# A change to a kernel

A Trainium2 kernel in raw Bass. Each change is traced through the code before it is run; then its result is given, and at the end why.

## The inputs

From the reference program:

~~~python
kernel_name = 'mk_adaln_ffn_d1_seqx_r4_e3015e'
_drawn_inputs = setup_inputs
def setup_inputs(seed: int=0):
    np.random.seed(seed)
    _w = jnp.asarray
    def _rec_inputs():
        import jax
        import jax.numpy as jnp
        _rk = jax.random.key(seed)
        x = -7.109e-05 + 0.9999 * jax.random.normal(jax.random.fold_in(_rk, 1), (64, 64, 1024), jnp.float32)
        _lenS = 64 - jax.random.randint(jax.random.fold_in(_rk, 7), (64,), 0, max(1, 64 // 4) + 1, jnp.int32)
        _lenS2 = 64 - jax.random.randint(jax.random.fold_in(_rk, 8), (64,), 0, max(1, 64 // 4) + 1, jnp.int32)
        itok_B_0_15 = jax.random.randint(jax.random.fold_in(_rk, 11), (64,), 0, 16, jnp.int32)
        return (x, itok_B_0_15)
    x, itok_B_0_15 = _rec_inputs()
    def _L0_cond_setup():
        import jax, jax.numpy as jnp
        import numpy as np
        NUM_CONDITIONS = 16
        IN_CH = 64
        OUT_CH = 64
        B = 64
        T = 1024
        key = jax.random.key(seed)
        k_x, k_w, k_c = jax.random.split(key, 3)
        x = jax.random.normal(k_x, (B, IN_CH, T), dtype=jnp.float32)
        bound = float(np.sqrt(6.0 / IN_CH))
        weights = jax.random.uniform(k_w, (NUM_CONDITIONS, IN_CH, OUT_CH), dtype=jnp.float32, minval=-bound, maxval=bound)
        condition = jax.random.randint(k_c, (B,), 0, NUM_CONDITIONS, dtype=jnp.int64)
        return {'x': x, 'weights': weights, 'condition': condition}
    _L0_cond_all = _L0_cond_setup()
    _L0_cond_in = {k: v for k, v in _L0_cond_all.items() if k in ('weights',)}
    del _L0_cond_all
    def _L0_ffn_setup():
        import jax, jax.numpy as jnp
        import numpy as np
        B, S, D_IN, D_OUT = (2, 512, 1024, 1024)
        E, K, R = (8, 2, 16)
        SCALING = 32.0 / 16.0
        key = jax.random.key(seed)
        ks = jax.random.split(key, 6)
        x = jax.random.normal(ks[0], (B, S, D_IN), dtype=jnp.float32)
        gate_w = jax.random.normal(ks[1], (E, D_IN), dtype=jnp.float32) * 0.02
        base_w = jax.random.normal(ks[2], (D_OUT, D_IN), dtype=jnp.float32) * 0.02
        base_b = jax.random.normal(ks[3], (D_OUT,), dtype=jnp.float32) * 0.02
        lora_A = jax.random.normal(ks[4], (E, R, D_IN), dtype=jnp.float32) * 0.02
        lora_B = jax.random.normal(ks[5], (E, D_OUT, R), dtype=jnp.float32) * 0.02
        return {'x': x, 'gate_w': gate_w, 'base_w': base_w, 'base_b': base_b, 'lora_A': lora_A, 'lora_B': lora_B}
    _L0_ffn_all = _L0_ffn_setup()
    _L0_ffn_in = {k: v for k, v in _L0_ffn_all.items() if k in ('gate_w', 'base_w', 'base_b', 'lora_A', 'lora_B')}
    del _L0_ffn_all
    return {'x': x, 'itok_B_0_15': itok_B_0_15, 'L0_cond_weights': _L0_cond_in['weights'], 'L0_ffn_gate_w': _L0_ffn_in['gate_w'], 'L0_ffn_base_w': _L0_ffn_in['base_w'], 'L0_ffn_base_b': _L0_ffn_in['base_b'], 'L0_ffn_lora_A': _L0_ffn_in['lora_A'], 'L0_ffn_lora_B': _L0_ffn_in['lora_B']}
def setup_inputs(seed=0):
    import zlib
    import numpy as np
    out = dict(_drawn_inputs(seed))
    spreads = {}
    factors = {'L0_ffn_base_b': 4.057}
    for name, (base, spread) in spreads.items():
        noise = np.random.default_rng([zlib.crc32(name.encode()), seed]).standard_normal(out[name].shape)
        drawn = base * np.exp(spread * noise) if base else spread * noise
        out[name] = jnp.asarray(drawn.astype(out[name].dtype))
    for name, factor in factors.items():
        out[name] = (out[name] * factor).astype(out[name].dtype)
    return out
~~~

## The kernel

This version passes the check below.

~~~python
from contextlib import ExitStack
import concourse.bass as bass
from concourse import mybir
ALU = mybir.AluOpType
ACT = mybir.ActivationFunctionType
F32 = mybir.dt.float32
F32R = mybir.dt.float32r
I32 = mybir.dt.int32
U32 = mybir.dt.uint32
AX_X = mybir.AxisListType.X
P = 128
TOP_K = 2
SCALING = 32.0 / 16.0
def adaln_ffn_kernel(
    nc: bass.Bass,
    x: bass.AP,
    condition: bass.AP,
    cond_w: bass.AP,
    proj_w: bass.AP,
    lora_b: bass.AP,
    base_b: bass.AP,
    out: bass.AP,
):
    B, CH, T = x.shape
    O = out.shape[2]
    ER = lora_b.shape[0]
    N = proj_w.shape[1]
    NE = N - O - ER
    RANK = ER // NE
    KT = T // P
    CONDITIONS = cond_w.shape[1] // CH
    assert cond_w.shape[0] == P
    PAIRS = B * CH // P
    HALF_K = KT // 2
    SQ = 32
    QUARTERS = P // SQ
    TQ = T // QUARTERS
    assert 2 * CH == P and ER == P and T == 2 * 512 and PAIRS % 4 == 0 and O % 8 == 0
    BW = (N + 2) // 3 + (N + 2) // 3 % 2
    BANKS = [(0, BW), (BW, 2 * BW), (2 * BW, N)]
    TAIL = O - 2 * BW
    RANKS = (TAIL, TAIL + ER)
    GATES = (TAIL + ER, TAIL + ER + NE)
    x_pairs = x.rearrange("(n two) c t -> n (two c) t", two=2)
    w_blocks = proj_w.rearrange("(p k) n -> k p n", k=KT)
    out_pairs = out.rearrange("(n two) c o -> n (two c) o", two=2)
    with ExitStack() as ctx:
        def sb(name, shape, dt):
            return ctx.enter_context(nc.sbuf_tensor(name, shape, dt))
        def sem(name):
            return ctx.enter_context(nc.semaphore(name))
        w_raw = sb("w_raw", [P, KT, N], F32)
        w_hi = sb("w_hi", [P, KT, N], F32R)
        w_lo = sb("w_lo", [P, KT, N], F32R)
        lb_raw = sb("lb_raw", [P, O], F32)
        lb_hi = sb("lb_hi", [P, O], F32R)
        lb_lo = sb("lb_lo", [P, O], F32R)
        bias = sb("bias", [P, O], F32)
        cw = sb("cw", [P, cond_w.shape[1]], F32)
        cw_parts = sb("cw_parts", [P, 2, cond_w.shape[1]], F32R)
        cond_sb = sb("cond_sb", [1, B], I32)
        ident = sb("ident", [P, P], F32)
        earlier = sb("earlier", [P, NE, NE], F32)
        x_sb = sb("x_sb", [P, 4, T], F32)
        x_parts = sb("x_parts", [P, 2, T], F32R)
        w_pair = sb("w_pair", [P, 2, P], F32)
        w_sel = sb("w_sel", [P, 2, 2, P], F32R)
        y_moved = sb("y_moved", [P, QUARTERS, TQ], F32)
        y_turned = sb("y_turned", [P, QUARTERS, KT, SQ], F32)
        y_hi = sb("y_hi", [P, 2, KT, P], F32R)
        y_lo = sb("y_lo", [P, 2, KT, P], F32R)
        res = sb("res", [P, 4, O], F32)
        logits_sb = sb("logits_sb", [P, NE], F32)
        top = sb("top", [P, 1], F32)
        below = sb("below", [P, NE], F32)
        exps = sb("exps", [P, NE], F32)
        greater = sb("greater", [P, NE, NE], F32)
        ties = sb("ties", [P, NE, NE], F32)
        rank = sb("rank", [P, NE], F32)
        chosen = sb("chosen", [P, NE], F32)
        sum_exps = sb("sum_exps", [P, 1], F32)
        scale = sb("scale", [P, 1], F32)
        gate = sb("gate", [P, NE], F32)
        low = sb("low", [P, ER], F32)
        lowT_hi = sb("lowT_hi", [P, P], F32R)
        lowT_lo = sb("lowT_lo", [P, P], F32R)
        acc = ctx.enter_context(nc.psum_tensor("acc", [P, 2, 3, 512], F32))
        mixed = ctx.enter_context(nc.psum_tensor("mixed", [P, 2, 512], F32))
        cond_in = sem("cond_in")
        cw_in = sem("cw_in")
        w_in = [sem(f"w_in{k}") for k in range(KT)]
        lb_in = sem("lb_in")
        bias_in = sem("bias_in")
        w_hi_ready = sem("w_hi_ready")
        w_ready = sem("w_ready")
        lb_hi_ready = sem("lb_hi_ready")
        lb_ready = sem("lb_ready")
        w_zero = sem("w_zero")
        first_lower = sem("first_lower")
        first_upper = sem("first_upper")
        cw_hi_ready = sem("cw_hi_ready")
        cw_ready = sem("cw_ready")
        ident_zero = sem("ident_zero")
        consts_ready = sem("consts_ready")
        x_in = [sem(f"x_in{i}") for i in range(4)]
        stored = [sem(f"stored{i}") for i in range(4)]
        x_hi_ready = sem("x_hi_ready")
        x_split = sem("x_split")
        moved = sem("moved")
        turned = sem("turned")
        sel_ready = sem("sel_ready")
        mix_done = sem("mix_done")
        y_hi_ready = sem("y_hi_ready")
        y_ready = sem("y_ready")
        proj_done = sem("proj_done")
        logits_ready = sem("logits_ready")
        top_ready = sem("top_ready")
        below_ready = sem("below_ready")
        exp_ready = sem("exp_ready")
        compared = sem("compared")
        ties_ready = sem("ties_ready")
        ahead_ready = sem("ahead_ready")
        rank_ready = sem("rank_ready")
        chosen_ready = sem("chosen_ready")
        sum_exps_ready = sem("sum_exps_ready")
        scale_ready = sem("scale_ready")
        gate_ready = sem("gate_ready")
        low_ready = sem("low_ready")
        lowT_done = sem("lowT_done")
        lowT_hi_ready = sem("lowT_hi_ready")
        lowT_ready = sem("lowT_ready")
        lora_done = sem("lora_done")
        sum_ready = sem("sum_ready")
        res_ready = sem("res_ready")
        def turned_half(h):
            return y_turned[:, :, h * HALF_K:(h + 1) * HALF_K, :].rearrange("p g k m -> p k g m")
        block = ctx.enter_context(nc.Block())
        LOOPS = (PAIRS - 4) // 4
        @block.sync
        def _(sp):
            sp.dma_start(cond_sb[:, :], condition).then_inc(cond_in, 16)
            def load_x(j, c):
                sp.dma_start(x_sb[:, c % 4, :], x_pairs[4 * j + c]).then_inc(x_in[c % 4], 16)
            load_x(0, 0)
            for k in range(KT):
                sp.dma_start(w_raw[:, k, :], w_blocks[k]).then_inc(w_in[k], 16)
                if k == 0:
                    load_x(0, 1)
            load_x(0, 2)
            sp.dma_start(bias[:, :], base_b.partition_broadcast(P)).then_inc(bias_in, 16)
            sp.dma_start(lb_raw[:, :], lora_b).then_inc(lb_in, 16)
            load_x(0, 3)
            def store(j, c):
                sp.wait_ge(res_ready, 4 * j + c + 1)
                sp.dma_start(out_pairs[4 * j + c], res[:, c % 4, :]).then_inc(stored[c % 4], 16)
            with sp.Fori(0, (PAIRS - 4) // 4) as j:
                for u in range(4):
                    sp.wait_ge(sum_ready, 4 * j + u + 3)
                    load_x(j, u + 4)
                    store(j, u)
            for n in range(PAIRS - 4, PAIRS - 1):
                store(0, n)
            last = PAIRS - 1
            sp.wait_ge(res_ready, PAIRS)
            sp.dma_start(out_pairs[last, :, 0:BW], res[:, last % 4, 0:BW]).then_inc(stored[last % 4], 16)
            sp.dma_start(out_pairs[last, :, 2 * BW:O], res[:, last % 4, 2 * BW:O]).then_inc(stored[last % 4], 16)
            sp.wait_ge(res_ready, PAIRS + 1)
            sp.dma_start(out_pairs[last, :, BW:2 * BW], res[:, last % 4, BW:2 * BW]).then_inc(stored[last % 4], 16)
            for i in range(4):
                sp.wait_ge(stored[i], 16 * (PAIRS // 4 + (2 if i == last % 4 else 0)))
        @block.gpsimd
        def _(pool):
            nc.gpsimd.memset(w_pair[:, :, :], 0.0).then_inc(w_zero, 1)
            nc.gpsimd.memset(w_sel[:, :, :, :].bitcast(F32), 0.0).then_inc(w_zero, 1)
            nc.gpsimd.memset(ident[:, :], 0.0).then_inc(ident_zero, 1)
            nc.gpsimd.memset(earlier[:, :, :], 0.0).then_inc(ident_zero, 1)
            pool.wait_ge(ident_zero, 2)
            for e in range(1, NE):
                nc.gpsimd.memset(earlier[:, e, 0:e], 1.0).then_inc(consts_ready, 1)
            nc.gpsimd.affine_select(out=ident[:, :], in_=ident[:, :], compare_op=ALU.not_equal, fill=1.0, base=0,
                                    pattern=[[-1, P]], channel_multiplier=1).then_inc(consts_ready, 1)
            def select_first(c):
                cond = pool.value_load(cond_sb[0:1, 2 * c:2 * c + 1], min_val=0, max_val=CONDITIONS - 1)
                nc.gpsimd.tensor_copy(w_pair[0:CH, c, 0:CH], cw[0:CH, bass.ds(cond * CH, CH)]) \
                    .then_inc(first_lower, 1)
            def select(j, c):
                n = 4 * j + c
                if c == 2:
                    pool.wait_ge(cw_ready, 1)
                else:
                    pool.wait_ge(sum_ready, n)
                pool.wait_ge(mix_done, 2 * n - 2)
                for b in range(2):
                    if b == 1:
                        pool.wait_ge(sel_ready, 2 * n - 3)
                    half = slice(b * CH, (b + 1) * CH)
                    cond = pool.value_load(cond_sb[0:1, bass.ds(8 * j + 2 * c + b, 1)], min_val=0,
                                           max_val=CONDITIONS - 1)
                    nc.gpsimd.tensor_copy(w_sel[half, c % 2, :, half], cw_parts[half, :, bass.ds(cond * CH, CH)]) \
                        .then_inc(sel_ready, 1)
            def add_bias(j, c):
                n = 4 * j + c
                if c >= 4:
                    pool.wait_ge(stored[c % 4], 16 * (j + c // 4))
                pool.wait_ge(x_in[c % 4], 16 * (j + c // 4 + 1))
                pool.wait_ge(sel_ready, 2 * n - 2 if c >= 3 else 2)
                nc.gpsimd.tensor_tensor(res[:, c % 4, :], x_sb[:, c % 4, :], bias[:, :], ALU.add).then_inc(sum_ready, 1)
            pool.wait_ge(cond_in, 16)
            pool.wait_ge(cw_in, 16)
            pool.wait_ge(w_zero, 2)
            select_first(0)
            select_first(1)
            pool.wait_ge(cw_hi_ready, 1)
            pool.wait_ge(first_lower, 2)
            nc.gpsimd.tensor_tensor(cw_parts[:, 1, :], cw[:, :], cw_parts[:, 0, :].bitcast(F32), ALU.subtract) \
                .then_inc(cw_ready, 1)
            select(0, 2)
            pool.wait_ge(bias_in, 16)
            for n in range(3):
                add_bias(0, n)
            select(0, 3)
            add_bias(0, 3)
            with pool.Fori(0, (PAIRS - 4) // 4) as j:
                for u in (4, 5, 6, 7):
                    select(j, u)
                    add_bias(j, u)
        @block.scalar
        def _(act):
            act.dma_start(cw[:, :], cond_w).then_inc(cw_in, 16)
            def y_high(j, c, h):
                n = 4 * j + c
                if c >= 2:
                    act.wait_ge(proj_done, n - 1)
                    act.wait_ge(turned, 2 * (n - 2) + h + 1)
                    y = turned_half(h)
                else:
                    act.wait_ge(mix_done, 2 * n + h + 1)
                    y = mixed[:, h, :].rearrange("p (k m) -> p k m", m=P)
                high = y_hi[:, c % 2, h * HALF_K:(h + 1) * HALF_K, :]
                if c >= 2:
                    high = high.rearrange("p k (g m) -> p k g m", m=SQ)
                nc.scalar.copy(high, y).then_inc(y_hi_ready, 1)
            def move(j, c):
                n = 4 * j + c
                if c >= 3:
                    act.wait_ge(turned, 2 * (n - 3) + 2)
                for h in range(2):
                    act.wait_ge(mix_done, 2 * n + h + 1)
                    for q in (2 * h, 2 * h + 1):
                        for g in range(QUARTERS):
                            last = nc.scalar.copy(y_moved[q * SQ:(q + 1) * SQ, g, :],
                                                  mixed[g * SQ:(g + 1) * SQ, h, q % 2 * TQ:(q % 2 + 1) * TQ])
                    last.then_inc(moved, 1)
            def x_high(j, c):
                n = 4 * j + c
                act.wait_ge(x_in[c % 4], 16 * (j + c // 4 + 1))
                if c >= 3:
                    act.wait_ge(mix_done, 2 * n)
                nc.scalar.copy(x_parts[:, 0, :], x_sb[:, c % 4, :]).then_inc(x_hi_ready, 1)
            def gate_exp(j, c):
                act.wait_ge(below_ready, 4 * j + c + 1)
                nc.scalar.activation(exps[:, :], below[:, :], ACT.Exp).then_inc(exp_ready, 1)
            def lowT_high(j, c):
                act.wait_ge(lowT_done, 4 * j + c + 1)
                if c >= 1:
                    act.wait_ge(lora_done, 4 * j + c)
                nc.scalar.copy(lowT_hi[:, :], mixed[:, 0, 0:P]).then_inc(lowT_hi_ready, 1)
            def w_high(k):
                act.wait_ge(w_in[k], 16)
                nc.scalar.copy(w_hi[:, k, :], w_raw[:, k, :]).then_inc(w_hi_ready, 1)
            w_high(0)
            y_high(0, 0, 0)
            y_high(0, 0, 1)
            w_high(1)
            w_high(2)
            act.wait_ge(cw_in, 16)
            nc.scalar.copy(cw_parts[:, 0, :], cw[:, :]).then_inc(cw_hi_ready, 1)
            w_high(3)
            y_high(0, 1, 0)
            w_high(4)
            y_high(0, 1, 1)
            for k in range(5, KT):
                w_high(k)
            x_high(0, 2)
            act.wait_ge(lb_in, 16)
            nc.scalar.copy(lb_hi[:, :], lb_raw[:, :]).then_inc(lb_hi_ready, 1)
            def step(j, c, split=True, ahead=True):
                gate_exp(j, c - 1)
                if ahead:
                    move(j, c + 1)
                lowT_high(j, c - 1)
                if ahead:
                    y_high(j, c + 1, 0)
                    y_high(j, c + 1, 1)
                if split:
                    x_high(j, c + 2)
            step(0, 1)
            with act.Fori(0, LOOPS) as j:
                for u in (2, 3, 4, 5):
                    step(j, u)
            step(0, PAIRS - 2, split=False)
            step(0, PAIRS - 1, split=False, ahead=False)
            gate_exp(0, PAIRS - 1)
            lowT_high(0, PAIRS - 1)
        @block.vector
        def _(dve):
            def y_low(j, c, h):
                dve.wait_ge(y_hi_ready, 2 * (4 * j + c) + h + 1)
                ks = slice(h * HALF_K, (h + 1) * HALF_K)
                y = turned_half(h) if c >= 2 else mixed[:, h, :].rearrange("p (k m) -> p k m", m=P)
                high = y_hi[:, c % 2, ks, :].bitcast(F32)
                low_part = y_lo[:, c % 2, ks, :]
                if c >= 2:
                    high = high.rearrange("p k (g m) -> p k g m", m=SQ)
                    low_part = low_part.rearrange("p k (g m) -> p k g m", m=SQ)
                nc.vector.tensor_tensor(low_part, y, high, ALU.subtract).then_inc(y_ready, 1)
            def turn(j, c):
                dve.wait_ge(moved, 2 * (4 * j + c - 2) + 2)
                squares = y_moved[:, :, :].rearrange("p g (a k) -> p g k a", k=KT)
                for h in range(2):
                    ks = slice(h * HALF_K, (h + 1) * HALF_K)
                    nc.vector.transpose(y_turned[:, :, ks, :], squares[:, :, ks, :]).then_inc(turned, 1)
            def x_low(j, c):
                dve.wait_ge(x_hi_ready, 4 * j + c - 1)
                nc.vector.tensor_tensor(x_parts[:, 1, :], x_sb[:, c % 4, :], x_parts[:, 0, :].bitcast(F32),
                                        ALU.subtract).then_inc(x_split, 1)
            def gating(j, c):
                n = 4 * j + c + 1
                logits = logits_sb[:, :]
                here = logits.unsqueeze(2).broadcast_to([P, NE, NE])
                other = logits.unsqueeze(1).broadcast_to([P, NE, NE])
                dve.wait_ge(proj_done, n)
                nc.vector.tensor_copy(logits_sb[:, :], acc[:, c % 2, 2, GATES[0]:GATES[1]]).then_inc(logits_ready, 1)
                dve.wait_ge(logits_ready, n)
                nc.vector.reduce_max(top[:, :], logits, AX_X).then_inc(top_ready, 1)
                nc.vector.tensor_tensor(ties[:, :, :], other, here, ALU.is_equal).then_inc(compared, 1)
                dve.wait_ge(top_ready, n)
                nc.vector.tensor_scalar(below[:, :], logits, top[:, :], None, ALU.subtract).then_inc(below_ready, 1)
                nc.vector.tensor_tensor(greater[:, :, :], other, here, ALU.is_gt).then_inc(compared, 1)
                dve.wait_ge(compared, 2 * n)
                nc.vector.tensor_tensor(ties[:, :, :], ties[:, :, :], earlier[:, :, :], ALU.mult) \
                    .then_inc(ties_ready, 1)
                dve.wait_ge(ties_ready, n)
                nc.vector.tensor_tensor(greater[:, :, :], greater[:, :, :], ties[:, :, :], ALU.add) \
                    .then_inc(ahead_ready, 1)
                dve.wait_ge(ahead_ready, n)
                nc.vector.reduce_sum(rank[:, :], greater[:, :, :], AX_X).then_inc(rank_ready, 1)
                dve.wait_ge(rank_ready, n)
                dve.wait_ge(exp_ready, n)
                nc.vector.scalar_tensor_tensor(out=chosen[:, :], in0=rank[:, :], scalar=float(TOP_K), in1=exps[:, :],
                                               op0=ALU.is_lt, op1=ALU.mult).then_inc(chosen_ready, 1)
                dve.wait_ge(chosen_ready, n)
                nc.vector.reduce_sum(sum_exps[:, :], chosen[:, :], AX_X).then_inc(sum_exps_ready, 1)
                dve.wait_ge(sum_exps_ready, n)
                nc.vector.reciprocal(scale[:, :], sum_exps[:, :]).then_inc(scale_ready, 1)
                dve.wait_ge(scale_ready, n)
                nc.vector.tensor_scalar(gate[:, :], chosen[:, :], scale[:, :], SCALING, ALU.mult, ALU.mult) \
                    .then_inc(gate_ready, 1)
                dve.wait_ge(gate_ready, n)
                if c >= 1:
                    dve.wait_ge(lowT_done, n - 1)
                nc.vector.tensor_tensor(low[:, :].rearrange("p (e r) -> p e r", r=RANK),
                                        acc[:, c % 2, 2, RANKS[0]:RANKS[1]].rearrange("p (e r) -> p e r", r=RANK),
                                        gate[:, :].unsqueeze(2).broadcast_to([P, NE, RANK]), ALU.mult) \
                    .then_inc(low_ready, 1)
            def lowT_low(j, c):
                n = 4 * j + c + 1
                dve.wait_ge(lowT_hi_ready, n)
                nc.vector.tensor_tensor(lowT_lo[:, :], mixed[:, 0, 0:P], lowT_hi[:, :].bitcast(F32), ALU.subtract) \
                    .then_inc(lowT_ready, 1)
            def finish(j, c):
                n = 4 * j + c + 1
                dve.wait_ge(lora_done, n)
                dve.wait_ge(sum_ready, n)
                add_bank(c, slice(0, 2))
                add_bank(c, 2).then_inc(res_ready, 1)
            def add_bank(c, b):
                if type(b) is slice:
                    part = res[:, c % 4, 0:2 * BW].rearrange("p (b m) -> p b m", b=2)
                    return nc.vector.tensor_tensor(part, acc[:, c % 2, b, 0:BW], part, ALU.add)
                lo, hi = BANKS[b][0], min(BANKS[b][1], O)
                part = res[:, c % 4, lo:hi]
                return nc.vector.tensor_tensor(part, acc[:, c % 2, b, 0:hi - lo], part, ALU.add)
            def w_low(k):
                dve.wait_ge(w_hi_ready, k + 1)
                nc.vector.tensor_tensor(w_lo[:, k, :], w_raw[:, k, :], w_hi[:, k, :].bitcast(F32),
                                        ALU.subtract).then_inc(w_ready, 1)
            dve.wait_ge(cond_in, 16)
            dve.wait_ge(cw_in, 16)
            dve.wait_ge(w_zero, 2)
            for c in range(2):
                cond = dve.value_load(cond_sb[0:1, 2 * c + 1:2 * c + 2], min_val=0, max_val=CONDITIONS - 1)
                nc.vector.tensor_copy(w_pair[CH:P, c, CH:P], cw[CH:P, bass.ds(cond * CH, CH)]).then_inc(first_upper, 1)
            w_low(0)
            y_low(0, 0, 0)
            y_low(0, 0, 1)
            for k in range(1, 4):
                w_low(k)
            y_low(0, 1, 0)
            w_low(4)
            y_low(0, 1, 1)
            for k in range(5, KT):
                w_low(k)
            x_low(0, 2)
            dve.wait_ge(consts_ready, NE)
            def step(j, c, split=True, ahead=True):
                gating(j, c - 1)
                if c == 1:
                    dve.wait_ge(lb_hi_ready, 1)
                    nc.vector.tensor_tensor(lb_lo[:, :], lb_raw[:, :], lb_hi[:, :].bitcast(F32), ALU.subtract) \
                        .then_inc(lb_ready, 1)
                if ahead:
                    turn(j, c + 1)
                lowT_low(j, c - 1)
                if ahead:
                    y_low(j, c + 1, 0)
                    y_low(j, c + 1, 1)
                finish(j, c - 1)
                if split:
                    x_low(j, c + 2)
            step(0, 1)
            with dve.Fori(0, LOOPS) as j:
                for u in (2, 3, 4, 5):
                    step(j, u)
            step(0, PAIRS - 2, split=False)
            step(0, PAIRS - 1, split=False, ahead=False)
            gating(0, PAIRS - 1)
            lowT_low(0, PAIRS - 1)
            dve.wait_ge(lora_done, PAIRS)
            dve.wait_ge(sum_ready, PAIRS)
            add_bank(PAIRS - 1, 2)
            add_bank(PAIRS - 1, 0).then_inc(res_ready, 1)
            dve.wait_ge(lora_done, PAIRS + 1)
            add_bank(PAIRS - 1, 1).then_inc(res_ready, 1)
        @block.tensor
        def _(pe):
            PRODUCTS = [(y_hi, w_hi), (y_hi, w_lo), (y_lo, w_hi)]
            def project(c, k, b, product):
                y_part, w_part = PRODUCTS[product]
                lo, hi = BANKS[b]
                return nc.tensor.matmul(acc[:, c % 2, b, 0:hi - lo], y_part[:, c % 2, k, :], w_part[:, k, lo:hi],
                                        start=(k == 0 and product == 0), stop=(k == KT - 1 and product == 2))
            def mix_early(c, h):
                if h == 0:
                    pe.wait_ge(x_in[c], 16)
                    pe.wait_ge(first_lower, c + 1)
                    pe.wait_ge(first_upper, c + 1)
                x_blocks = x_sb[:, c, :].rearrange("p (m k) -> p k m", k=KT)
                for k in range(HALF_K):
                    last = nc.tensor.matmul(mixed[:, h, k * P:(k + 1) * P], x_blocks[:, h * HALF_K + k, :],
                                            w_pair[:, c, :], start=True, stop=True)
                last.then_inc(mix_done, 1)
            def mix(j, c):
                n = 4 * j + c
                pe.wait_ge(x_split, n - 1)
                pe.wait_ge(sel_ready, 2 * n - 2)
                if c >= 3:
                    pe.wait_ge(moved, 2 * (n - 2))
                    pe.wait_ge(lowT_ready, n - 2)
                for h in range(2):
                    for w_part, x_part in ((0, 0), (0, 1), (1, 0)):
                        last = nc.tensor.matmul(mixed[:, h, :], w_sel[:, c % 2, w_part, :],
                                                x_parts[:, x_part, h * 512:(h + 1) * 512],
                                                start=(w_part + x_part == 0), stop=(w_part == 1))
                    last.then_inc(mix_done, 1)
            def transpose_low(j, c):
                pe.wait_ge(low_ready, 4 * j + c + 1)
                nc.tensor.transpose(mixed[:, 0, 0:P], low[:, :], ident[:, :]).then_inc(lowT_done, 1)
            def experts(c, b):
                lo, hi = BANKS[b][0], min(BANKS[b][1], O)
                for low_part, lb_part in ((lowT_hi, lb_hi), (lowT_hi, lb_lo), (lowT_lo, lb_hi)):
                    last = nc.tensor.matmul(acc[:, c % 2, b, 0:hi - lo], low_part[:, :], lb_part[:, lo:hi],
                                            start=False, stop=(low_part is lowT_lo), skip_group_check=True)
                return last
            def first_step():
                for k in range(KT):
                    if k % HALF_K == 0:
                        pe.wait_ge(y_hi_ready, k // HALF_K + 1)
                    pe.wait_ge(w_hi_ready, k + 1)
                    for b in range(3):
                        project(0, k, b, 0)
                    pe.wait_ge(w_ready, k + 1)
                    for b in range(3):
                        project(0, k, b, 1)
                    if k % HALF_K == 0:
                        pe.wait_ge(y_ready, k // HALF_K + 1)
                    for b in range(3):
                        done = project(0, k, b, 2)
                    if k == 0:
                        mix_early(1, 0)
                        pe.wait_ge(y_ready, 2)
                        mix_early(1, 1)
                done.then_inc(proj_done, 1)
            def step(j, c):
                s = 4 * j + c
                if c >= 2:
                    mix(j, c + 1)
                if c >= 2:
                    pe.wait_ge(res_ready, s - 1)
                for k in range(KT):
                    if k % HALF_K == 0:
                        pe.wait_ge(y_ready, 2 * s + k // HALF_K + 1)
                    for product in range(3):
                        for b in range(3):
                            done = project(c, k, b, product)
                    if k == 1 and c == 1:
                        mix(j, c + 1)
                    if k == 3:
                        pe.wait_ge(moved, 2 * (s - 1) + 1)
                        transpose_low(j, c - 1)
                    if k == 5:
                        if c == 1:
                            pe.wait_ge(lb_ready, 1)
                        pe.wait_ge(lowT_ready, s)
                        for b in range(3):
                            last = experts(c - 1, b)
                        last.then_inc(lora_done, 1)
                done.then_inc(proj_done, 1)
            def last_step(c):
                pe.wait_ge(res_ready, c - 1)
                pe.wait_ge(y_ready, 2 * c + 2)
                for b in (2, 0, 1):
                    for k in range(KT):
                        for product in range(3):
                            done = project(c, k, b, product)
                        if b == 2 and k == 5:
                            transpose_low(0, c - 1)
                        if b == 1 and k == 0:
                            transpose_low(0, c)
                        if b == 1 and k == 4:
                            pe.wait_ge(lowT_ready, c + 1)
                            experts(c, 2)
                            experts(c, 0).then_inc(lora_done, 1)
                    if b == 2:
                        done.then_inc(proj_done, 1)
                        pe.wait_ge(lowT_ready, c)
                        for before in range(3):
                            last = experts(c - 1, before)
                        last.then_inc(lora_done, 1)
                    if b == 1:
                        experts(c, 1).then_inc(lora_done, 1)
            pe.wait_ge(consts_ready, NE)
            mix_early(0, 0)
            mix_early(0, 1)
            first_step()
            step(0, 1)
            with pe.Fori(0, LOOPS) as j:
                for u in (2, 3, 4, 5):
                    step(j, u)
            step(0, PAIRS - 2)
            last_step(PAIRS - 1)
def kernel(**inputs):
    import numpy as np
    import concourse.bacc as bacc
    from concourse.bass_utils import run_bass_kernel_spmd
    x = np.ascontiguousarray(inputs["x"])
    lora_a = np.asarray(inputs["L0_ffn_lora_A"])
    E, R, T = lora_a.shape
    base_w = np.asarray(inputs["L0_ffn_base_w"])
    cond_w = np.asarray(inputs["L0_cond_weights"])
    cond_cols = cond_w.transpose(1, 0, 2).reshape(cond_w.shape[1], -1)
    arrays = {
        "x": x,
        "condition": np.ascontiguousarray(inputs["itok_B_0_15"]).reshape(1, -1),
        "cond_w": np.ascontiguousarray(np.concatenate([cond_cols, cond_cols])),
        "proj_w": np.ascontiguousarray(np.concatenate(
            [base_w, lora_a.reshape(E * R, T), np.asarray(inputs["L0_ffn_gate_w"])]).T),
        "lora_b": np.ascontiguousarray(np.asarray(inputs["L0_ffn_lora_B"]).transpose(0, 2, 1)).reshape(E * R, -1),
        "base_b": np.ascontiguousarray(inputs["L0_ffn_base_b"]),
    }
    nc = bacc.Bacc("TRN2", target_bir_lowering=False, num_devices=1)
    args = [nc.dram_tensor(f"in_{name}", a.shape, mybir.dt.from_np(a.dtype), kind="ExternalInput").ap()
            for name, a in arrays.items()]
    shape = (x.shape[0], x.shape[1], base_w.shape[0])
    out = nc.dram_tensor("out", shape, mybir.dt.float32, kind="ExternalOutput").ap()
    adaln_ffn_kernel(nc, *args, out)
    r = run_bass_kernel_spmd(nc, [{f"in_{name}": a for name, a in arrays.items()}], core_ids=[0])
    return r.results[0]["out"]
~~~

## The check

Each version is built for the chip and then run in the instruction-level simulator with its race detector on. The run must end, and the outputs must be finite and agree with the reference within bounds. A version can fail by a data race, a semaphore race, a deadlock, NaN or inf, wrong values, a read of memory that it has not written, or a refusal by the build. The simulator fills memory that was never written with NaN and refuses most reads of bytes that still belong to an earlier tile.

## Change 1, to the kernel above

~~~diff
--- before.py
+++ after.py
@@ -155,7 +155,7 @@
                 sp.dma_start(out_pairs[4 * j + c], res[:, c % 4, :]).then_inc(stored[c % 4], 16)
             with sp.Fori(0, (PAIRS - 4) // 4) as j:
                 for u in range(4):
-                    sp.wait_ge(sum_ready, 4 * j + u + 3)
+                    sp.wait_ge(sum_ready, 4 * j + u + 1)
                     load_x(j, u + 4)
                     store(j, u)
             for n in range(PAIRS - 4, PAIRS - 1):
@@ -188,7 +188,7 @@
                 if c == 2:
                     pool.wait_ge(cw_ready, 1)
                 else:
-                    pool.wait_ge(sum_ready, n)
+                    pool.wait_ge(sum_ready, n - 2)
                 pool.wait_ge(mix_done, 2 * n - 2)
                 for b in range(2):
                     if b == 1:
@@ -199,11 +199,9 @@
                     nc.gpsimd.tensor_copy(w_sel[half, c % 2, :, half], cw_parts[half, :, bass.ds(cond * CH, CH)]) \
                         .then_inc(sel_ready, 1)
             def add_bias(j, c):
-                n = 4 * j + c
                 if c >= 4:
                     pool.wait_ge(stored[c % 4], 16 * (j + c // 4))
                 pool.wait_ge(x_in[c % 4], 16 * (j + c // 4 + 1))
-                pool.wait_ge(sel_ready, 2 * n - 2 if c >= 3 else 2)
                 nc.gpsimd.tensor_tensor(res[:, c % 4, :], x_sb[:, c % 4, :], bias[:, :], ALU.add).then_inc(sum_ready, 1)
             pool.wait_ge(cond_in, 16)
             pool.wait_ge(cw_in, 16)
@@ -216,14 +214,23 @@
                 .then_inc(cw_ready, 1)
             select(0, 2)
             pool.wait_ge(bias_in, 16)
-            for n in range(3):
-                add_bias(0, n)
-            select(0, 3)
-            add_bias(0, 3)
-            with pool.Fori(0, (PAIRS - 4) // 4) as j:
+            pool.wait_ge(w_ready, KT)
+            pool.wait_ge(sel_ready, 2)
+            add_bias(0, 0)
+            def step(j, c, ahead=True, beside_turn=True):
+                if ahead:
+                    select(j, c + 2)
+                    pool.wait_ge(sel_ready, 8 * j + 2 * c + 2)
+                if beside_turn:
+                    pool.wait_ge(moved, 8 * j + 2 * c)
+                add_bias(j, c)
+            for n in (1, 2, 3):
+                step(0, n)
+            with pool.Fori(0, (PAIRS - 8) // 4) as j:
                 for u in (4, 5, 6, 7):
-                    select(j, u)
-                    add_bias(j, u)
+                    step(j, u)
+            for n in range(PAIRS - 4, PAIRS):
+                step(0, n, ahead=(n + 2 < PAIRS), beside_turn=(n + 1 < PAIRS))
         @block.scalar
         def _(act):
             act.dma_start(cw[:, :], cond_w).then_inc(cw_in, 16)
~~~

### Trace

1. The hunks, in order.
- Hunk 1, SP loop: the wait before `load_x(j, u + 4)` drops from `sum_ready` ≥ 4j+u+3 to 4j+u+1. It touches `x_sb` slots and `x_in`.
- Hunk 2, `select`: `sum_ready` ≥ n becomes n−2. It touches `w_sel` and the Pool order.
- Hunk 3, `add_bias`: the `sel_ready` wait is removed.
- Hunk 4, Pool schedule: waits on `w_ready`, `sel_ready` and `moved` are added. `select` runs two pairs ahead of `add_bias`. The loop has (PAIRS−8)//4 trips and an unrolled tail. No memory or operand is new.

2. Numbers. PAIRS = 64·64/128 = 32, KT = 8, LOOPS = 7. The new Pool loop has 6 trips.
- `sum_ready` = n+1 after add_bias(n).
- `mix_done` = 2n+2 after mix(n).
- `sel_ready` = 2n−2 after select(n), n ≥ 2.
- `moved` = 2n−2 after move(n), n ≥ 2.
- `x_split` = n−1 after x_low(n), n ≥ 2.

3. New Pool order: select(2), the waits, add_bias(0). Step n is then select(n+2), `sel_ready` ≥ 2n+2, `moved` ≥ 2n, add_bias(n).
- Steps run for n = 1..3, for 4..27 in the loop (j = 0..5), and for 28..31 in the tail.
- `ahead` holds up to n = 29, which gives select(31). `beside_turn` holds up to n = 30.
- Totals are `sel_ready` 60, `sum_ready` 32, highest `moved` wait 60. ACT runs move(2)..move(31), which gives 60.
- In the tail, `stored[c % 4]` ≥ 16·(28//4) = 112 means seven stores of that slot, pairs 0, 4, .., 24 for slot 0. Those are the right ones.
- The highest condition index is 2·31+1 = 63, inside `cond_sb`.

4. Readers of `x_sb` slot n%4 that must finish before load_x(n+4) overwrites it: add_bias(n) on Pool; `mix_early` on PE for n = 0, 1; x_high(n) on ACT and x_low(n) on DVE for n ≥ 2. Does `sum_ready` ≥ n+1 cover them all?
- In the old code, ≥ n+3 meant add_bias(n+2), after select(n+2), which waits `mix_done` ≥ 2n+2. That is mix(n) complete.
- n = 0: add_bias(0) follows select(2), which waits `mix_done` ≥ 2, so both halves of mix_early(0) are complete.
- n = 1: add_bias(1) follows select(3), which waits `mix_done` ≥ 4, so mix_early(1) is complete.
- n = 2: select(4) waits `mix_done` ≥ 6, which is mix(2). That mix waited `x_split` ≥ 1, so x_low(2) and x_high(2) are complete.
- n = 27, the last SP trip (j = 6, u = 3, wait ≥ 28): select(29) waits `mix_done` ≥ 56, which is mix(27), behind `x_split` ≥ 26.
- add_bias(n) itself raises the semaphore on completion. `pool.wait_ge(mix_done, 2 * n - 2)` in `select` closes the question for every reload.

5. Can two increments meet one wait on a Pool semaphore? Consecutive Pool instructions are not a barrier between Q7 cores, per the Trainium skill page "GPSIMD Engine Reference".
- `sum_ready`: add_bias(n) follows select(n+2), which waits `sum_ready` ≥ (n+2)−2 = n, so add_bias(n−1) is complete. For n = 1, select(3) waits ≥ 1.
- `sel_ready`: the second copy waits 2n−3. The first copy of select(n+2) comes after `sel_ready` ≥ 2(n−1)+2 = 2n of the previous step, so select(n+1) is complete. For select(3), the new `pool.wait_ge(sel_ready, 2)` does this. The wait removed in hunk 3 is thus replaced.
- Tail steps 30 and 31 have `ahead` false, so no `sum_ready` wait stands directly before add_bias(30) or add_bias(31). These need a transitive check.

6. add_bias(30) waits `moved` ≥ 60, which is move(31). Move(31) waited `mix_done` from mix(31), and PE issues mix(31) at the start of step(30).
- mix(31) follows PE step 29's `res_ready` ≥ 28 (finish(27)), so it knows `sum_ready` ≥ 28.
- It also waits `lowT_ready` ≥ 29 (lowT_low(28) on DVE, after finish(27)), which again gives 28.
- It waits `sel_ready` ≥ 60, which is select(31), behind `sum_ready` ≥ 29, so add_bias(28) is complete.
- `stored[2]` ≥ 112 is store(26), which gives 27. `x_in[2]` ≥ 128 is load_x(30), behind `sum_ready` ≥ 27.
- No chain reaches `sum_ready` ≥ 30, so add_bias(29) is not known complete when add_bias(30) issues.

7. add_bias(31) waits only `stored[3]` ≥ 112 (store(27), `res_ready` ≥ 28) and `x_in[3]` ≥ 128 (`sum_ready` ≥ 28). The increments of add_bias(29), (30) and (31) therefore have no semaphore order among them.
- Waiters on those values are finish(29) at `sum_ready` ≥ 30, finish(30) at ≥ 31, and the DVE tail at ≥ 32.
- The old code kept every add_bias from pair 3 on ordered with `pool.wait_ge(sum_ready, n)` in `select`, through pair 31.
- The same GPSIMD page states that each core works its own 16 partitions in order and that an instruction completes when all eight cores are done. Each core finishes its share of add_bias(29) before its share of add_bias(30). All three are elementwise over all 128 partitions, so completion of 30 implies completion of 29.
- The increments are on one engine's queue, so value 30 cannot come from add_bias(30) alone. The code also chains same-engine increments elsewhere: `first_lower` from two Pool copies is waited at 1 by PE in `mix_early(0, 0)`. The closure rests on per-core order, and it is thinner than an explicit wait.

8. Deadlock? add_bias(n) needs move(n+1), in ACT step(n), which needs mix(n+1).
- mix(n+1) needs select(n+1), from Pool step n−1, plus `x_split` ≥ n, `moved` ≥ 2(n−1) and `lowT_ready` ≥ n−1.
- x_low(n+1) is in DVE step n−1, after finish(n−2), which needs `sum_ready` ≥ n−1, already given.
- x_high(n+1) needs load_x(n+1), behind `sum_ready` ≥ n−2 and, in SP order, store(n−4).
- move(n+1) follows gate_exp(n−1), which needs projection n−1. That needs `res_ready` ≥ n−2, an earlier pair.
- Start: `w_ready` ≥ 8 comes from the DVE prologue, which needs mix_early and the ACT copies. select(3) needs `mix_done` ≥ 4 from first_step. `moved` ≥ 2 needs mix(2), with `sel_ready` 2 and `x_split` 1, neither behind add_bias.
- Every chain that leads back to an add_bias reaches one of a lower pair, so no cycle forms.

9. `w_sel` slot c%2: select(n) overwrites what mix(n−2) read, and `mix_done` ≥ 2n−2 is exactly mix(n−2). `res` slot n%4: add_bias(n) waits for store(n−4) through `stored`. finish(n) waits `sum_ready` ≥ n+1 before it reads the slot. `bias_in` is still waited before add_bias(0).

10. Forecast. The riskiest new access is load_x(n+4) overwriting `x_sb` behind `sum_ready` ≥ n+1. It is closed by `pool.wait_ge(mix_done, 2 * n - 2)` in select(n+2), which now precedes add_bias(n). Counts match and no cycle exists. The remaining risk is the last three `sum_ready` increments, ordered only by the Pool queue, which could be reported as a semaphore race. The version is expected to pass.

Verdict before the run: it passes the check (chance of passing: 70 in 100).

### Result

The version passed the check. It also gave the right result on a Trainium2 chip.

## Why change 1 passed

A near version failed with a data race:

~~~text
RaceCondition: Serialization hazard (Pool instruction with Q7 core 0 reading SBUF partitions 64-79 then Pool instruction with Q7 core 4 reading SBUF partitions 64-79): the earlier instruction is Pool instruction #22 and engine Pool is only synchronized with Pool instructions through #21 when the current instruction issues; two Q7 cores both reading, or both writing, the same 16 SBUF partitions at the same time can corrupt data and hang the Pool engine (seen on trn2 hardware). Make the Pool engine wait for the earlier instruction's completion before it issues the current one.
Earlier instruction:
[cut]
~~~

From that version to this one:

~~~diff
--- before.py
+++ after.py
@@ -188,4 +188,6 @@
                 if c == 2:
                     pool.wait_ge(cw_ready, 1)
+                else:
+                    pool.wait_ge(sum_ready, n - 2)
                 pool.wait_ge(mix_done, 2 * n - 2)
                 for b in range(2):
@@ -214,8 +216,10 @@
             pool.wait_ge(bias_in, 16)
             pool.wait_ge(w_ready, KT)
+            pool.wait_ge(sel_ready, 2)
             add_bias(0, 0)
             def step(j, c, ahead=True, beside_turn=True):
                 if ahead:
                     select(j, c + 2)
+                    pool.wait_ge(sel_ready, 8 * j + 2 * c + 2)
                 if beside_turn:
                     pool.wait_ge(moved, 8 * j + 2 * c)
~~~

The weak place is the new Pool order, where `select(j, c + 2)` and `add_bias(j, c)` alternate on one queue. For `b == 1`, `select` copies from `cw_parts[half, ...]` starting at partition 64. Q7 cores are counted from the operand's start partition, so core 0 reads partitions 64-79. `add_bias` starts at partition 0, so core 4 reads partitions 64-79.

The deciding rule comes from the message: two Q7 cores both reading, or both writing, the same 16 partitions at once can corrupt data and hang Pool. The later instruction must wait for the earlier one's completion. The message reports core 0 first, then core 4. The upper copy of `select` is the only Pool instruction whose input starts at partition 64, so the pair is such a copy followed by an `add_bias`. The first such pair in program order is the upper copy of `select(0, 2)` followed by `add_bias(0, 0)`, which had no `sel_ready` wait in the near version.

Of the three added waits, the two on `sel_ready` keep this version right. `pool.wait_ge(sel_ready, 2)` covers both copies of select(2) before add_bias(0). `pool.wait_ge(sel_ready, 8 * j + 2 * c + 2)` is 2n+2, the count after select(n+2), before add_bias(n). `pool.wait_ge(sum_ready, n - 2)` holds select(n+2) until add_bias(n−1) completes, but the 2n−3 wait on `sel_ready` before the upper copy already closes the reverse order. In the original kernel, the `sel_ready` wait inside `add_bias` did this work. The tail add_bias(29) to add_bias(31) all start at partition 0, so each core stays on its own partitions.

The trace in hindsight. The trace reached the right lines partly by a different cause. Step 5 decided it, naming all three waits, but it read them as ordering increments on `sum_ready` and `sel_ready`. It never saw that the upper `select` copy and `add_bias` put different cores on partitions 64-79. Steps 4, 8 and 9 correctly closed the `x_sb` reload, the deadlock question and the slot reuse. Step 7 rested partly on "The code also chains same-engine increments elsewhere", which is analogy, not proof. The pass settles that the checker accepts the three tail `sum_ready` increments without explicit waits between them.

To carry over. When Pool instructions are reordered, compare their start partitions, not only those of direct neighbours: where they differ (here 64 against 0), check that Pool waits for the earlier one's completion before it issues the later one, in both orders, even when the two only read.
